# A change to a kernel

A Trainium2 kernel in raw Bass. Each change is traced through the code before it is run; then its result is given, and at the end why.

## The inputs

From the reference program:

~~~python
kernel_name = 'mk_hybrid_d1_jaxref_r8_379b2b'
~~~

The reference program's inputs, by name, type and shape:

~~~text
L0_attn_a_x: float32 [4, 512, 128]
L0_attn_a_Wq: float32 [128, 128]
L0_attn_a_Wk: float32 [128, 128]
L0_attn_a_Wv: float32 [128, 128]
L0_attn_a_Wo: float32 [128, 128]
L0_attn_a_bo: float32 [128]
L0_attn_b_A: float32 [256, 16]
L0_attn_b_Bm: float32 [256, 16]
L0_attn_b_Cm: float32 [16, 256]
L0_attn_b_Dv: float32 [256]
L0_attn_b_W_dt: float32 [256, 1]
L0_attn_b_conv_w: float32 [256, 1, 3]
L0_attn_b_W_in: float32 [512, 128]
L0_attn_b_W_out: float32 [128, 256]
L0_ffn_Wg: float32 [8, 128]
L0_ffn_bg: float32 [8]
L0_ffn_bias: float32 [8]
L0_ffn_W1: float32 [8, 512, 128]
L0_ffn_b1: float32 [8, 512]
L0_ffn_W2: float32 [8, 128, 512]
L0_ffn_b2: float32 [8, 128]
L0_ffn_Ws1: float32 [512, 128]
L0_ffn_bs1: float32 [512]
L0_ffn_Ws2: float32 [128, 512]
L0_ffn_bs2: float32 [128]
~~~

## The kernel

This version passes the check below. Parts that the changes do not touch are left out, as marked.

~~~python
from contextlib import ExitStack
import numpy as np
import concourse.bass as bass
from concourse import mybir
ALU = mybir.AluOpType
ACT = mybir.ActivationFunctionType
AX = mybir.AxisListType
F32 = mybir.dt.float32
F16 = mybir.dt.float16
I32 = mybir.dt.int32
BF16 = mybir.dt.bfloat16
P = 128
D = 128
B = 4
L = 512
TT = L // P
H = 16
HD = D // H
W2 = 64
MAX_AT = 6 * HD
E = 8
X = E + 1
F = 512
C = F // P
N = 16
ED = 256
# ... lines 27 to 30 left out
FFNS = 2
# ... lines 32 to 37 left out
PROBS = sum(L - P * j for j in range(TT))
# ... lines 39 to 48 left out
X_SCALE = 2.0 ** 12
# ... lines 50 to 54 left out
    order = [("xn", 0), ("qk", 0), ("v", 0), ("kT", 0, 0), ("qT", 0, 0), ("kT", 0, 1), ("qT", 0, 1)]
# ... lines 56 to 58 left out
        after = n + 1 < PAIRS
# ... lines 60 to 74 left out
                      5: [("kT", a + 1, 0), ("qT", a + 1, 0)], 6: [("kT", a + 1, 1), ("qT", a + 1, 1)]}.get(p, [])
    return order + [("w", QUADS - 1), ("at", B - 1), ("wo", B - 1)]
# ... lines 77 to 84 stand in the diff
BASE_AT = ROW_AT + NT
# ... lines 86 to 92 stand in the diff
    def of_shared(r, b):
        return [("su", r, b, c) for c in range(C)]
# ... lines 95 to 130 left out
AT = {unit: i for i, unit in enumerate(bank_order())}
def bank_of(unit):
# ... lines 133 to 140 stand in the diff
                        cos_in, sin_in, ident_dram, neg_eye_in, mask_qk_in, mask_kq_in, out):
    with ExitStack() as ctx:
        def sb(name, shape, dt=F32):
            return ctx.enter_context(nc.sbuf_tensor(name, shape, dt))
        def sem(name):
            return ctx.enter_context(nc.semaphore(name))
        ps = ctx.enter_context(nc.psum_tensor("ps", [P, 8, 512], F32))
# ... lines 148 to 155 left out
        gate_rows = sb("gate_rows", [2, TT, E])
        a_mat = sb("a_mat", [P, 2, N])
        bm = sb("bm", [P, 2, N])
        cm = sb("cm", [N, ED])
# ... lines 160 to 167 stand in the diff
        ident16 = sb("ident16", [P, P], BF16)
        neg_eye = sb("neg_eye", [P, 2, P], BF16)
# ... lines 170 to 176 left out
        x_all = sb("x_all", [P, B, TT, D])
        bias_rows = sb("bias_rows", [P, F], BF16)
        grids = sb("grids", [P, GRIDS])
        counts = sb("counts", [P, 2, P], BF16)
        ident_f16 = sb("ident_f16", [P, P], F16)
        stats = sb("stats", [P, TT, 6])
        mean_sum = sb("mean_sum", [P, TT])
        mean_dif = sb("mean_dif", [P, TT])
        sq_sum = sb("sq_sum", [P, TT])
        mean = sb("mean", [P, TT])
        spacer = sb("spacer", [P, 1])
        var_eps = sb("var_eps", [P, TT])
# ... lines 189 to 191 left out
        qk_sb = sb("qk_sb", [P, TT, 2 * D])
        xout = qk_sb[:, 0:2, :].rearrange("p a (b d) -> p (a b) d", d=D)
        rope_c = sb("rope_c", [P, TT, 2 * D])
# ... lines 195 to 200 left out
        heads_arena = sb("heads_arena", [P, 8192])
# ... lines 202 to 204 left out
        probs = sb("probs", [P, 2, 2, PROBS])
# ... lines 206 to 218 left out
        two_rows = sb("two_rows", [P, TT, 2])
        row_sum = sb("row_sum", [P, TT])
        idx = sb("idx", [P, FFNS, B, TT, 2], I32)
        of_row = sb("of_row", [P, TT, 2, E])
        wts_raw = sb("wts_raw", [P, TT, 2])
        wts = sb("wts", [P, FFNS, B, TT, 2])
# ... lines 225 to 227 left out
        expert_of = sb("expert_of", [P, NT])
        tiles_past = sb("tiles_past", [P, NT])
        first_row = sb("first_row", [P, NT])
# ... lines 231 to 236 stand in the diff
        tops_part = sb("tops_part", [P, 2 * PIECES])
# ... lines 238 to 247 left out
        def part(t, at, shape, dt=F32):
            size = int(np.prod(shape)) * (1 if dt == F32 else 2) // (1 if dt == F32 else 4)
            names = " ".join("abcd"[:len(shape)])
# ... lines 251 to 274 stand in the diff
        diff = part(q_words, 2048, [2, L])
        decay, step = (q_words[0:N, 3072 + L * i:3072 + L * (i + 1)] for i in range(2))
        k_words = k_tok[:].rearrange("p t h w -> p (t h w)").bitcast(F32)
        u_in = k_words[0:N, 0:L]
# ... lines 279 to 292 stand in the diff
        consts_in = sem("consts_in")
        ident_in = sem("ident_in")
        ffn_in = sem("ffn_in")
        scan_in = sem("scan_in")
        pads_set = sem("pads_set")
# ... lines 298 to 318 left out
        bias_added = sem("bias_added")
# ... lines 320 to 326 stand in the diff
        rows_ready = sem("rows_ready")
        x16_ready = sem("x16_ready")
# ... lines 329 to 331 left out
        scattered = [sem(f"scattered{b}") for b in range(B)]
        map_ready = sem("map_ready")
        bias_ready = sem("bias_ready")
        own_high_ready = sem("own_high_ready")
        own_low_ready = sem("own_low_ready")
        xg_loaded = [sem(f"xg_loaded{i}") for i in range(XG)]
        high_t_ready = sem("high_t_ready")
        low_t_ready = sem("low_t_ready")
        y_stored = [sem(f"y_stored{i}") for i in range(YT)]
        gathered = [sem(f"gathered{i}") for i in range(2)]
        combined = sem("combined")
# ... lines 343 to 355 left out
                      (mask_kq, mask_kq_in), (wo, wo_in), (bo, bo_in)]
# ... lines 357 to 363 stand in the diff
        def whole_row(t):
            return t.rearrange("p e f -> p (e f)" if len(t.shape) == 3 else "p e c d -> p (e c d)")
# ... lines 366 to 378 left out
        def _(sp):
            sp.dma_start(x_all[:, 0], x_dram[0]).then_inc(x_loaded[0], 16)
            sp.dma_start(ident[:], ident_dram).then_inc(ident_in, 16)
            for dst, src in attn_loads:
                sp.dma_start(whole(dst), src).then_inc(consts_in, 16)
            sp.dma_start(x_all[:, 1], x_dram[1]).then_inc(x_loaded[1], 16)
            for dst, src in ffn_loads:
                sp.dma_start(whole(dst), src).then_inc(ffn_in, 16)
            for b in (2, 3):
# ... lines 388 to 418 stand in the diff
                sp.wait_ge(combined, B + b + 1)
                sp.dma_start(out_dram[b], x_all[:, b]).then_inc(out_stored, 16)
            sp.wait_ge(out_stored, 16 * B)
        @block.gpsimd
        def _(pool):
            def inverse_root(n):
# ... lines 425 to 431 stand in the diff
            nc.gpsimd.memset(q_tok[:].bitcast(I32), 0)
            nc.gpsimd.memset(k_tok[:].bitcast(I32), 0).then_inc(pads_set, 1)
            pool.wait_ge(pads_set, 2)
            nc.gpsimd.memset(k_tok[:, :, :, MAX_AT:MAX_AT + 2], -1.0).then_inc(pads_set, 1)
            nc.gpsimd.memset(v_tok[:], 0.0).then_inc(pads_set, 1)
            pool.wait_ge(pads_set, 4)
            nc.gpsimd.memset(v_tok[:, :, :, :, HD:HD + 1], 1.0).then_inc(pads_set, 1)
# ... lines 439 to 448 left out
            def link(ins):
                steps[0] += 1
                ins.then_inc(pool_step, 1)
                pool.wait_ge(pool_step, steps[0])
# ... lines 453 to 493 left out
            for a in range(1, B):
# ... lines 495 to 498 left out
                if a == 1:
                    pool.wait_ge(tops_found, 1)
                    nc.gpsimd.partition_all_reduce(bounds[:, 0:3], tops[:, 0:3], P,
                                                   bass.bass_isa.ReduceOp.max).then_inc(bounds_ready, 1)
            norms = [B]
            def next_root():
                inverse_root(norms[0])
# ... lines 506 to 566 stand in the diff
                if i >= 2:
                    scatter(1, i - 2)
# ... lines 569 to 576 stand in the diff
                act.wait_ge(slot_full[slot_of(unit)], filled(unit))
# ... lines 578 to 647 left out
            nc.scalar.copy(wa[:], ps[0:N, of, 0:1]).then_inc(bank_free[of], 1)
            of = take2(("sw",))
            nc.scalar.copy(step_w[:], ps[:, of, 0:STEP_AT + N]).then_inc(bank_free[of], 1)
            def tokens_T(r, b):
                g = r * B + b
                of = take2(("gx", r, b))
                if g >= 2:
                    act.wait_ge(x16_ready, g - 1)
                nc.scalar.copy(xnT2[:, b % 2, :], ps[:, of, :]).then_inc(bank_free[of], 1)
# ... lines 657 to 667 stand in the diff
                    of = take2(("su", r, b, c))
                    if c == 0 and g >= 1:
                        act.wait_ge(own_low_ready, 2 * g)
                    nc.scalar.activation(hid[:, c, :], ps[:, of, :], ACT.Gelu, bias=b1[:, E * C + c:E * C + c + 1],
                                         scale=up_back[:]).then_inc(bank_free[of], 1)
                    if c % 2 == 1:
                        act.wait_ge(bank_free[of], count_of(("su", r, b, c)))
                        act.wait_ge(bank_free[bank_of(("su", r, b, c - 1))], count_of(("su", r, b, c - 1)))
                        if g >= 1:
                            before = ("sd", (g - 1) // B, (g - 1) % B)
                            act.wait_ge(bank_full[bank_of(before)], count_of(before))
                        two = slice(c - 1, c + 1)
                        nc.scalar.activation(hid16[:, 0, two], hid[:, two], ACT.Identity,
                                             scale=hid_scale[:]).then_inc(own_high_ready, 1)
            def route_T(r, b):
                g = r * B + b
                of = take2(("rt", r, b))
                if g >= 1:
                    before = ("ba", (g - 1) // B, (g - 1) % B)
                    act.wait_ge(bank_full[bank_of(before)], count_of(before))
                nc.scalar.copy(routeT[:], ps[0:X, of, :]).then_inc(bank_free[of], 1)
            def tiles(r):
                for s in range(NT):
                    n = r * NT + s
                    of = take2(("up", r, s))
                    if n >= HT:
                        act.wait_ge(low_t_ready, n - HT + 1)
                    nc.scalar.activation(hid_t[:, n % HT, :], ps[:, of, :], ACT.Gelu, scale=up_back[:]).then_inc(bank_free[of], 1)
                    act.wait_ge(bank_free[of], count_of(("up", r, s)))
                    if n >= HT:
                        before = ("dn", (n - HT) // NT, (n - HT) % NT)
                        act.wait_ge(bank_full[bank_of(before)], count_of(before))
                    nc.scalar.activation(hid16_t[:, n % HT, 0, :], hid_t[:, n % HT, :], ACT.Identity,
                                         scale=hid_scale[:]).then_inc(high_t_ready, 1)
# ... lines 702 to 753 left out
        def _(pe):
# ... lines 755 to 923 left out
            def give2(unit):
                assert AT[unit] == given[0], unit
                given[0] += 1
                if AT[unit] >= BANKS:
                    pe.wait_ge(bank_free[bank_of(unit)], count_of(unit) - 1)
                return bank_of(unit)
            def read2(unit):
                pe.wait_ge(bank_free[bank_of(unit)], count_of(unit))
            def full(unit, mm):
                mm.then_inc(bank_full[bank_of(unit)], 1)
            to = give2(("wa",))
            for c in range(2):
                mm = pe.matmul(ps[0:N, to, 0:1], a_mat[:, c, :], wdt[:, c:c + 1], start=(c == 0), stop=(c == 1))
# ... lines 937 to 942 stand in the diff
            def tokens_T(r, b):
                g = r * B + b
                to = give2(("gx", r, b))
                for t in range(TT):
                    pe.wait_ge(xf_ready, g * TT + t + 1)
                    mm = pe.transpose(ps[:, to, t * P:(t + 1) * P], xf[:, b % 2, t, :], ident[:])
                full(("gx", r, b), mm)
# ... lines 950 to 955 stand in the diff
                    mm = pe.matmul(ps[:, to, t * E:(t + 1) * E], xnT2[:, b % 2, t * P:(t + 1) * P], wg[:], start=False,
# ... lines 957 to 999 left out
            def tiles(r):
                pe.wait_ge(map_ready, r + 1)
                pe.wait_ge(bias_ready, 1)
# ... lines 1003 to 1012 stand in the diff
                    to = give2(("up", r, s))
                    for c in range(C):
                        pe.matmul(ps[:, to, c * P:(c + 1) * P], bias_rows[:, c * P:(c + 1) * P],
                                  which[:, s:s + 1].broadcast_to([P, P]), start=(c == 0), stop=False, skip_group_check=True)
                    read2(("tr", r, s))
                    for c in range(C):
                        for w, v in PRODUCTS:
                            mm = pe.matmul(ps[:, to, c * P:(c + 1) * P],
                                           w1[:, w, bass.ds(expert[s], 1), c * P:(c + 1) * P].rearrange("p o f -> p (o f)"),
                                           xgT[:, (r * NT + s) % GT, v, :], start=False, stop=(v == 1), skip_group_check=True)
                    full(("up", r, s), mm)
                def down(s):
                    n = r * NT + s
                    to = give2(("dn", r, s))
                    pe.wait_ge(low_t_ready, n + 1)
                    for c in range(C):
                        for k, (w, v) in enumerate(PRODUCTS):
                            mm = pe.matmul(ps[:, to, 0:D], hid16_t[:, n % HT, v, c * P:(c + 1) * P],
                                           w2[:, w, bass.ds(expert[s], 1), c, :].rearrange("p o d -> p (o d)"),
                                           start=(c == 0 and k == 0), stop=(c == C - 1 and k == 2))
                    full(("dn", r, s), mm)
                for k in range(NT + LAG):
                    if k < NT:
                        turn(k)
                    if 1 <= k <= NT:
                        up(k - 1)
                    if k >= LAG:
                        down(k - LAG)
# ... lines 1041 to 1045 left out
                full(("sx", b), mm)
            def scan_project(b):
# ... lines 1048 to 1054 stand in the diff
                for name, k in (("xs", 2), ("xc", 0)):
                    for c in range(2):
# ... lines 1057 to 1108 left out
        def _(dve):
            class Links:
                def __init__(self, semaphore):
                    self.semaphore, self.n = semaphore, 0
                def __call__(self, ins):
                    self.n += 1
                    ins.then_inc(self.semaphore, 1)
                    dve.wait_ge(self.semaphore, self.n)
            pre_link = Links(pre_step)
            core_link = Links(core_step)
            post_link = Links(post_step)
# ... lines 1120 to 1126 stand in the diff
                mean_e, sq_e, mean_o, sq_o = (stats[:, :, i] for i in (1, 2, 4, 5))
                nc.vector.tensor_tensor(mean_sum[:], mean_e, mean_o, ALU.add)
# ... lines 1129 to 1136 stand in the diff
                for t in range(TT):
                    nc.vector.tensor_scalar(to[:, t, :], src[:, t, :], mean[:, t:t + 1], rstd[:, t:t + 1],
                                            ALU.subtract, ALU.mult).then_inc(ready, 1)
            def rope_first():
                of = take(("qk", 0))
                even, odd = slice(0, HD, 2), slice(1, HD, 2)
                for t in range(TT):
# ... lines 1144 to 1150 left out
                    for to, part in ((even, odd), (odd, even)):
                        ins = nc.vector.tensor_tensor(s_to[:, :, :, to], qk[:, :, :, part], all_heads(sin, to), ALU.mult)
# ... lines 1153 to 1310 left out
            def tokens(r, b):
                g = r * B + b
                if g >= 2:
                    before = ("gx", (g - 2) // B, (g - 2) % B)
                    dve.wait_ge(bank_full[bank_of(before)], count_of(before))
                    dve.wait_ge(rows_ready, g - 1)
                next_apply(x_all[:, b], xf[:, b % 2], xf_ready)
            def tokens_split(r, b):
                g = r * B + b
                dve.wait_ge(bank_free[bank_of(("gx", r, b))], count_of(("gx", r, b)))
# ... lines 1321 to 1329 stand in the diff
                dve.wait_ge(bank_free[bank_of(("gg", r, b))], count_of(("gg", r, b)))
                for t in range(TT):
                    ins = nc.vector.max(best[:, t, :], sc[:, t, :])
# ... lines 1333 to 1335 left out
                for t in range(TT):
                    ins = nc.vector.match_replace(left[:, t, :], taken[:, t, :], sc[:, t, :], -2.0)
                post_link(ins)
                if g >= 1:
                    for name in ("gr", "rt"):
                        before = (name, (g - 1) // B, (g - 1) % B)
# ... lines 1342 to 1346 left out
            def place(r, b):
# ... lines 1348 to 1352 left out
                post_link(nc.vector.tensor_tensor(rows_of[:], earlier[:, 0:TT], filled_rows[:].unsqueeze(1).broadcast_to([P, TT, E]),
                                                  ALU.add))
                nc.vector.tensor_tensor(filled_rows[:], earlier[:, TT], filled_rows[:], ALU.add).then_inc(bank_free[of], 1)
                post_link(nc.vector.tensor_tensor(rows_of[:], rows_of[:], sel[:], ALU.mult))
# ... lines 1357 to 1362 stand in the diff
                post_link(nc.vector.tensor_tensor(of_row[:], of_row[:], route[:, :, 0:E].unsqueeze(2).broadcast_to([P, TT, 2, E]),
                                                  ALU.mult))
                post_link(nc.vector.tensor_reduce(wts_raw[:], of_row[:], AX.X, ALU.add))
                post_link(nc.vector.tensor_scalar(wts[:, r, b], wts_raw[:], down_back[:], None, ALU.mult))
            def map_tiles(r):
                dve.wait_ge(bank_free[bank_of(("gr", r, B - 1))], count_of(("gr", r, B - 1)))
# ... lines 1369 to 1375 left out
                post_link(nc.vector.tensor_reduce(expert_of[:], past[:], AX.X, ALU.add))
                post_link(nc.vector.tensor_tensor(past[:], past[:], tiles_of[:].unsqueeze(1).broadcast_to([P, NT, E]), ALU.mult))
                post_link(nc.vector.tensor_reduce(tiles_past[:], past[:], AX.X, ALU.add))
# ... lines 1379 to 1384 stand in the diff
            def shared_low(r, b):
                g = r * B + b
                for half in range(2):
                    two = slice(2 * half, 2 * half + 2)
                    dve.wait_ge(own_high_ready, g * 2 + half + 1)
                    nc.vector.scalar_tensor_tensor(hid16[:, 1, two], hid[:, two], hid_scale[:], hid16[:, 0, two], ALU.mult,
                                                   ALU.subtract).then_inc(own_low_ready, 1)
            def shared_add(r, b):
# ... lines 1393 to 1398 left out
                nc.vector.tensor_tensor(x_flat, ps[:, of, :], x_flat, ALU.add).then_inc(bank_free[of], 1)
                dve.wait_ge(bank_free[of], count_of(("ba", r, b)))
            def tiles(r):
                def turned(s):
                    n = r * NT + s
                    of = take2(("tr", r, s))
                    if n >= GT:
                        before = ("up", (n - GT) // NT, (n - GT) % NT)
# ... lines 1407 to 1423 stand in the diff
                    if 1 <= k - 1 <= NT:
                        low(k - 2)
                    if k >= LAG:
# ... lines 1427 to 1436 stand in the diff
                ins.then_inc(combined, 1)
                dve.wait_ge(combined, r * B + b + 1)
            def scan_apply(b):
                if b >= 2:
                    dve.wait_ge(residual_ready, b - 1)
                    dve.wait_ge(bank_full[bank_of(("sx", b - 2))], count_of(("sx", b - 2)))
# ... lines 1443 to 1454 left out
            def scan_conv(b):
                for c in range(2):
                    dve.wait_ge(centre_ready, b * 2 + c + 1)
                    ins = nc.vector.scalar_tensor_tensor(xcv[:, b % 2, c, 1:L], ps[:, bank_of(("xc", b, c)), 0:L - 1], conv[:, c, 0:1],
                                                         xcv[:, b % 2, c, 1:L], ALU.mult, ALU.add)
                post_link(ins)
                for c in range(2):
                    of = bank_of(("xc", b, c))
                    ins = nc.vector.scalar_tensor_tensor(xcv[:, b % 2, c, 0:L - 1], ps[:, of, 1:L], conv[:, c, 2:3],
                                                         xcv[:, b % 2, c, 0:L - 1], ALU.mult, ALU.add).then_inc(bank_free[of], 1)
            def scan_y(b):
# ... lines 1466 to 1474 left out
                for c in range(2):
                    dve.wait_ge(bank_free[bank_of(("xc", b, c))], count_of(("xc", b, c)))
                    ins = nc.vector.tensor_tensor(diff[:, c, :], xcv[:, b % 2, c, :], y[:, c, :], ALU.subtract)
                ins.then_inc(diff_ready, 1)
                dve.wait_ge(diff_ready, b + 1)
            def scan_z(b):
                for c in range(2):
                    dve.wait_ge(gate_ready, b * 2 + c + 1)
                    post_link(nc.vector.tensor_tensor(diff[:, c, :], diff[:, c, :], gate[:, c, :], ALU.mult))
                    if b >= 1:
                        dve.wait_ge(bank_full[bank_of(("mo", b - 1))], count_of(("mo", b - 1)))
                    nc.vector.tensor_tensor(z[:, c, :], diff[:, c, :], y[:, c, :], ALU.add).then_inc(z_ready, 1)
            def scan_add(b):
                of = take2(("mo", b))
                dve.wait_ge(residual_ready, b + 1)
                x_flat = x_all[:, b].rearrange("p t d -> p (t d)")
                nc.vector.tensor_tensor(x_flat, ps[:, of, :], x_flat, ALU.add).then_inc(bank_free[of], 1)
# ... lines 1492 to 1500 stand in the diff
                    place(0, i - 1)
# ... lines 1502 to 1509 left out
            for i in range(B + 2):
# ... lines 1511 to 1527 left out
                if i >= 2:
# ... lines 1529 to 1535 stand in the diff
                    tokens(1, i - 1)
# ... lines 1537 to 1540 left out
def shape_constants():
# ... lines 1542 to 1545 left out
    scale = np.array([1.0 / HD, 1.0])[:, None]
# ... lines 1547 to 1549 left out
    def halves(a):
        return np.tile(a.reshape(2, W2, P).transpose(1, 0, 2), (2, 1, 1)).astype(mybir.dt.np(BF16))
    later = np.arange(P)[None, :] > np.arange(P)[:, None]
    rows = np.arange(P)
    grids = np.zeros((P, GRIDS), np.float32)
    grids[:, 0:TILES_OF] = P * np.arange(TILES_OF)
    grids[:, S_AT:S_AT + NT] = np.arange(NT)
    grids[:, ROW_AT:ROW_AT + NT] = P * np.arange(NT)
    grids[:, BASE_AT:BASE_AT + E] = B * L * np.arange(E)
# ... lines 1559 to 1564 stand in the diff
        "neg_eye": halves(NEG_ROOT * np.eye(P)),
        "mask_qk": halves(-NEG_ROOT * later), "mask_kq": halves(-NEG_ROOT * later.T),
    }
def kernel(**inputs):
# ... lines 1569 to 1575 left out
    arrays = {
# ... lines 1577 to 1595 left out
        "b1e": np.tile(a["L0_ffn_b1"], (3, 1)),
# ... lines 1597 to 1608 left out
~~~

## The check

Each version is built for the chip and then run in the instruction-level simulator with its race detector on. The run must end, and the outputs must be finite and agree with the reference within bounds. A version can fail by a data race, a semaphore race, a deadlock, NaN or inf, wrong values, a read of memory that it has not written, or a refusal by the build. The simulator fills memory that was never written with NaN and refuses most reads of bytes that still belong to an earlier tile.

## Change 1, to the kernel above

~~~diff
--- before.py
+++ after.py
@@ -77,8 +77,10 @@
 TURN = {unit: i for i, unit in enumerate(ring_order())}
 NT = 2 * B * L // P + E - 1
 ROWS = 17 * 1024
+ROW = 2 * D + 4
+RESULTS = 2 * B * L + 4 * P
 TILES_OF = B * L // P
-XG, GT, HT, YT = 4, 3, 3, 4
+XG, GT, HT, YT = 7, 3, 3, 4
 LAG = 3
 S_AT = TILES_OF
 ROW_AT = S_AT + NT
@@ -86,7 +88,9 @@
 ONES_AT = BASE_AT + E
 MOD_AT = ONES_AT + E
 PART_AT = MOD_AT + 1
-GRIDS = PART_AT + 3
+TOK_AT = PART_AT + 3
+FILL_AT = TOK_AT + B * TT
+GRIDS = FILL_AT + ROW
 BANKS = 8
 def bank_order():
     order = [("wa",), ("sw",)]
@@ -133,8 +137,6 @@
     return AT[unit] % BANKS
 def count_of(unit):
     return AT[unit] // BANKS + 1
-def uses(r, s, of, n):
-    return r * len(range(s % of, n, of)) + s // of + 1
 def hybrid_block_kernel(nc, x_in, wqkv_in, wo_in, bo_in, w1_in, b1_in, w2_in, b2_in, wg_in, gate_rows_in,
                         a_in, bm_in, cm_in, dv_in, wdt_in, conv_in, win_in, win_rows_in, wout_in, b1e_in, grids_in,
                         counts_in,
@@ -160,8 +162,6 @@
         dv = sb("dv", [P, 2])
         wdt = sb("wdt", [P, 2])
         conv = sb("conv", [P, 2, K])
-        win_rows = sb("win_rows", [P, 2, D])
-        wout = sb("wout", [P, 2, D])
         cos = sb("cos", [P, TT, 2, HD])
         sin = sb("sin", [P, TT, 2, HD])
         ident = sb("ident", [P, P])
@@ -231,6 +231,8 @@
         which = sb("which", [P, NT], BF16)
         tile_expert = sb("tile_expert", [P, NT], I32)
         tile_row = sb("tile_row", [P, NT], I32)
+        list_end = sb("list_end", [P, NT])
+        goes_to = sb("goes_to", [P, YT], I32)
         arena = sb("arena", [P, 2 * X * F])
         w1_raw = arena[:, 0:X * F].rearrange("p (e f) -> p e f", e=X)
         w2_raw = arena[:, X * F:2 * X * F].rearrange("p (e c d) -> p e c d", e=X, c=C)
@@ -251,24 +253,24 @@
             sizes = dict(zip("abcd", shape))
             flat = t[:, at:at + size]
             return (flat if dt == F32 else flat.bitcast(dt)).rearrange(f"p ({names}) -> p {names}", **sizes)
+        probs_words = probs[:].rearrange("p a b c -> p (a b c)")
         xf = part(heads_arena, 0, [2, TT, D])
         xnT2 = part(heads_arena, 1024, [2, L])
-        xrow = part(heads_arena, 2048, [2, TT, 2, D], F16)
+        xrow = part(probs_words, 3584, [2, TT, ROW], F16)
+        xrow_words = probs_words[:, 3584:3584 + TT * ROW].rearrange("p (a t w) -> p a t w", a=2, t=TT)
         x16T = part(heads_arena, 3072, [2, 2, L], F16)
         xsf = part(heads_arena, 4096, [2, TT, D])
         xsT = part(heads_arena, 5120, [2, L])
         xs = part(heads_arena, 6144, [2, 2, L])
         hid = part(arena, 0, [C, L])
         hid16 = part(arena, 2048, [2, C, L], F16)
-        yg = part(arena, 4096, [2, 2, TT, D])
-        xg = part(arena, 6144, [XG, 2 * D], F16)
+        yg = part(arena, 4096, [2, TT, 2, D])
         xgT = part(arena, 6656, [GT, 2, P], F16)
         hid_t = part(arena, 7040, [HT, F])
         y_t = part(arena, 8576, [YT, D])
-        probs_words = probs[:].rearrange("p a b c -> p (a b c)")
         xcv = part(probs_words, 0, [2, 2, L])
         hid16_t = part(probs_words, 2048, [HT, 2, F], F16)
-        bias_tmp = probs_words[:, 3584:5120]
+        bias_tmp = heads_arena[:, 2048:3072]
         q_words = q_tok[:].rearrange("p a t h w -> p (a t h w)").bitcast(F32)
         y = part(q_words, 0, [2, L])
         gate = part(q_words, 1024, [2, L])
@@ -279,14 +281,18 @@
         state = k_words[0:N, L:3 * L].rearrange("p (a l) -> p a l", a=2)
         bias_parts = k_words[:, 3 * L:4 * L].bitcast(BF16).rearrange("p (a f) -> p a f", a=2)
         win = rope_c[:].rearrange("p t d -> p (t d)")[:, 0:2 * ED]
+        win_rows, wout = (rope_c[:].rearrange("p t d -> p (t d)")[:, i:i + 2 * D].rearrange("p (c d) -> p c d", c=2)
+                          for i in (2 * ED, 2 * ED + 2 * D))
         b1e = rope_s[:].rearrange("p t d -> p (t d)")[0:3 * E, 0:F]
         v_words = v_tok[:].rearrange("p a t h w -> p (a t h w)")
+        qk_words = qk_sb[:].rearrange("p t d -> p (t d)")
         z = part(v_words, 0, [2, L])
-        xf_scaled = part(v_words, 1024, [TT, D])
+        xg = part(qk_words, 0, [XG, ROW], F16)
+        xg_words = qk_words[:, 0:XG * ROW // 2].rearrange("p (a w) -> p a w", a=XG)
         over = part(v_words, 1536, [E, TILES_OF])
         past = part(v_words, 1536 + E * TILES_OF, [NT, E])
-        rows_dram = nc.dram_tensor("rows_dram", [ROWS, 2 * D], F16, kind="Internal")
-        y_dram = nc.dram_tensor("y_dram", [ROWS, D], F32, kind="Internal")
+        rows_dram = [nc.dram_tensor(f"rows_dram{r}", [ROWS, ROW // 2], I32, kind="Internal") for r in range(FFNS)]
+        y_dram = nc.dram_tensor("y_dram", [RESULTS, D], F32, kind="Internal")
         slot_full = [sem(f"slot_full{s}") for s in range(RING)]
         slot_free = [sem(f"slot_free{s}") for s in range(RING)]
         x_loaded = [sem(f"x_loaded{b}") for b in range(B)]
@@ -320,7 +326,8 @@
         bank_full = [sem(f"bank_full{i}") for i in range(BANKS)]
         bank_free = [sem(f"bank_free{i}") for i in range(BANKS)]
         late_in = sem("late_in")
-        zero_set = sem("zero_set")
+        goes_to_ready = sem("goes_to_ready")
+        scale_rows_ready = sem("scale_rows_ready")
         zeroed = sem("zeroed")
         post_step = sem("post_step")
         xf_ready = sem("xf_ready")
@@ -357,7 +364,7 @@
         ffn_loads = [(wg, wg_in), (gate_rows, gate_rows_in), (w1_raw, w1_in),
                      (b1, b1_in), (w2_raw, w2_in), (b2, b2_in), (grids, grids_in), (counts, counts_in)]
         scan_loads = [(a_mat, a_in), (bm, bm_in), (cm, cm_in), (dv, dv_in), (wdt, wdt_in), (conv, conv_in),
-                      (win_rows, win_rows_in), (wout, wout_in)]
+                      ]
         block = ctx.enter_context(nc.Block())
         def whole(t):
             return t[:] if not isinstance(t, bass.AP) else t
@@ -388,31 +395,33 @@
                 sp.dma_start(x_all[:, b], x_dram[b]).then_inc(x_loaded[b], 16)
             for dst, src in scan_loads:
                 sp.dma_start(whole(dst), src).then_inc(scan_in, 16)
-            sp.wait_ge(zero_set, 1)
-            for dram, zeros in ((rows_dram, bias_rows[:].bitcast(F16)), (y_dram, bias_rows[:].bitcast(F32))):
-                sp.dma_start(dram.ap().rearrange("(n p k) d -> p n (k d)", p=P, k=2),
-                             zeros.unsqueeze(1).broadcast_to([P, ROWS // (2 * P), zeros.shape[1]])).then_inc(zeroed, 16)
+            sp.wait_ge(ffn_in, 16 * len(ffn_loads))
+            fill = grids[:, FILL_AT:FILL_AT + ROW].bitcast(I32)
+            for r in range(FFNS):
+                sp.dma_start(rows_dram[r].ap().rearrange("(n p k) d -> p n (k d)", p=P, k=2),
+                             fill.unsqueeze(1).broadcast_to([P, ROWS // (2 * P), ROW])).then_inc(zeroed, 16)
             sp.wait_ge(slot_free[slot_of(("wo", B - 1))], filled(("wo", B - 1)))
             sp.dma_start(win, win_in).then_inc(late_in, 16)
+            sp.dma_start(win_rows, win_rows_in).then_inc(late_in, 16)
+            sp.dma_start(wout, wout_in).then_inc(late_in, 16)
             sp.dma_start(b1e, b1e_in).then_inc(late_in, 16)
             def tiles(r):
-                def load(s):
-                    sp.wait_ge(bank_full[bank_of(("tr", r, s - XG))], count_of(("tr", r, s - XG))) if s >= XG else None
-                    row = sp.value_load(tile_row[0:1, s:s + 1], min_val=0, max_val=ROWS - P)
-                    sp.dma_start(xg[:, s % XG, :], rows_dram.ap()[bass.ds(row, P), :]).then_inc(xg_loaded[s % XG], 16)
-                def store(s):
-                    sp.wait_ge(bank_free[bank_of(("dn", r, s))], count_of(("dn", r, s)))
-                    row = sp.value_load(tile_row[0:1, s:s + 1], min_val=0, max_val=ROWS - P)
-                    sp.dma_start(y_dram.ap()[bass.ds(row, P), :], y_t[:, s % YT, :]).then_inc(y_stored[s % YT], 16)
                 sp.wait_ge(map_ready, r + 1)
                 for b in range(B):
                     sp.wait_ge(scattered[b], 16 * 2 * TT * (r + 1))
-                for s in range(XG):
-                    load(s)
                 for s in range(NT):
-                    if s + XG < NT:
-                        load(s + XG)
-                    store(s)
+                    n = r * NT + s
+                    if n >= XG:
+                        sp.wait_ge(goes_to_ready, n - XG + 1)
+                    row = sp.value_load(tile_row[0:1, s:s + 1], min_val=0, max_val=ROWS - P)
+                    sp.dma_start(xg_words[:, n % XG, :].bitcast(I32), rows_dram[r].ap()[bass.ds(row, P), :]).then_inc(xg_loaded[n % XG], 16)
+                for q in range(YT):
+                    sp.wait_ge(y_stored[q], 16 * len(range(q, (r + 1) * NT, YT)))
+                for b in range(B):
+                    if (r, b) >= (0, 2):
+                        sp.wait_ge(combined, r * B + b - 1)
+                    sp.dma_start(yg[:, b % 2], y_dram.ap()[2 * L * b:2 * L * (b + 1), :].rearrange("(t p k) d -> p t k d", t=TT, k=2)
+                                 ).then_inc(gathered[b % 2], 16)
             tiles(0)
             tiles(1)
             for b in range(B):
@@ -425,7 +434,7 @@
                 pool.wait_ge(var_ready, n + 1)
                 nc.gpsimd.tensor_tensor(rstd[:], var_eps[:], minus_half[:], ALU.pow).then_inc(rstd_ready, 1)
             nc.gpsimd.memset(minus_half[:], -0.5).then_inc(pads_set, 1)
-            nc.gpsimd.memset(bias_rows[:].bitcast(I32), 0).then_inc(zero_set, 1)
+            nc.gpsimd.memset(bias_rows[:].bitcast(I32), 0)
             nc.gpsimd.memset(ones[:], 1.0)
             pool.wait_ge(pads_set, 1)
             inverse_root(0)
@@ -506,61 +515,57 @@
                 norms[0] += 1
             def bias_table():
                 pool.wait_ge(scales_ready, 1)
-                pool.wait_ge(late_in, 32)
-                pool.wait_ge(zeroed, 32)
+                pool.wait_ge(late_in, 64)
                 rows = slice(0, 3 * E)
-                scaled, rest, part = (bias_tmp[rows, i * F:(i + 1) * F] for i in range(3))
+                scaled, rest = (bias_tmp[rows, i * F:(i + 1) * F] for i in range(2))
                 high, low = bias_parts[rows, 0, :], bias_parts[rows, 1, :]
                 link(nc.gpsimd.tensor_scalar(scaled, b1e, up_scale[rows], X_SCALE, ALU.mult, ALU.mult))
                 link(nc.gpsimd.tensor_copy(high, scaled))
                 link(nc.gpsimd.tensor_tensor(rest, scaled, high, ALU.subtract))
                 link(nc.gpsimd.tensor_copy(low, rest))
                 link(nc.gpsimd.tensor_tensor(rest, rest, low, ALU.subtract))
-                nc.gpsimd.tensor_scalar(part, high, grids[rows, PART_AT:PART_AT + 1], None, ALU.mult)
+                link(nc.gpsimd.tensor_scalar(rest, rest, grids[rows, PART_AT + 2:PART_AT + 3], None, ALU.mult))
                 link(nc.gpsimd.tensor_scalar(scaled, low, grids[rows, PART_AT + 1:PART_AT + 2], None, ALU.mult))
-                link(nc.gpsimd.tensor_tensor(part, part, scaled, ALU.add))
-                link(nc.gpsimd.tensor_scalar(rest, rest, grids[rows, PART_AT + 2:PART_AT + 3], None, ALU.mult))
-                nc.gpsimd.tensor_tensor(bias_rows[rows, :], part, rest, ALU.add).then_inc(bias_ready, 1)
+                link(nc.gpsimd.tensor_tensor(rest, rest, scaled, ALU.add))
+                link(nc.gpsimd.tensor_scalar(scaled, high, grids[rows, PART_AT:PART_AT + 1], None, ALU.mult))
+                nc.gpsimd.tensor_tensor(bias_rows[rows, :], rest, scaled, ALU.add).then_inc(bias_ready, 1)
             def split_rows(r, b):
                 g = r * B + b
                 pool.wait_ge(xf_ready, TT * (g + 1))
                 if g >= 2:
                     pool.wait_ge(scattered[(b - 2) % B], 16 * 2 * TT * ((g - 2) // B + 1))
-                high, low = (xrow[:, b % 2, :, k, :] for k in range(2))
-                link(nc.gpsimd.tensor_scalar(high, xf[:, b % 2], X_SCALE, None, ALU.mult))
-                link(nc.gpsimd.tensor_scalar(xf_scaled[:], xf[:, b % 2], X_SCALE, None, ALU.mult))
-                nc.gpsimd.tensor_tensor(low, xf_scaled[:], high, ALU.subtract).then_inc(rows_ready, 1)
+                high, low = (xrow[:, b % 2, :, k * D:(k + 1) * D] for k in range(2))
+                link(nc.gpsimd.tensor_copy(high, xf[:, b % 2]))
+                nc.gpsimd.tensor_tensor(low, xf[:, b % 2], high, ALU.subtract).then_inc(rows_ready, 1)
             def scatter(r, b):
                 g = r * B + b
                 pool.wait_ge(idx_ready, g + 1)
                 pool.wait_ge(rows_ready, g + 1)
                 for t in range(TT):
                     for k in range(2):
-                        nc.gpsimd.indirect_dma_start(rows_dram.ap(), bass.IndirectOffsetOnAxis(ap=idx[:, r, b, t, k:k + 1], axis=0),
-                                                     xrow[:, b % 2, t].rearrange("p k d -> p (k d)"), None).then_inc(scattered[b], 16)
-            def gather(r, b):
-                if b == 0:
-                    for q in range(YT):
-                        pool.wait_ge(y_stored[q], 16 * (r + 1) * len(range(q, NT, YT)))
-                if (r, b) >= (0, 2):
-                    pool.wait_ge(combined, r * B + b - 1)
-                for k in range(2):
-                    for t in range(TT):
-                        nc.gpsimd.indirect_dma_start(yg[:, b % 2, k, t, :], None, y_dram.ap(),
-                                                     bass.IndirectOffsetOnAxis(ap=idx[:, r, b, t, k:k + 1], axis=0)
-                                                     ).then_inc(gathered[b % 2], 16)
+                        nc.gpsimd.indirect_dma_start(rows_dram[r].ap(), bass.IndirectOffsetOnAxis(ap=idx[:, r, b, t, k:k + 1], axis=0),
+                                                     xrow_words[:, b % 2, t, :].bitcast(I32), None).then_inc(scattered[b], 16)
+            def tiles(r):
+                for s in range(NT):
+                    n = r * NT + s
+                    pool.wait_ge(goes_to_ready, n + 1)
+                    pool.wait_ge(bank_free[bank_of(("dn", r, s))], count_of(("dn", r, s)))
+                    nc.gpsimd.indirect_dma_start(y_dram.ap(), bass.IndirectOffsetOnAxis(ap=goes_to[:, n % YT:n % YT + 1], axis=0),
+                                                 y_t[:, n % YT, :], None).then_inc(y_stored[n % YT], 16)
             for i in range(B + 1):
                 if i < B:
                     next_root()
-                if i == 0:
-                    bias_table()
                 if i < B:
                     split_rows(0, i)
+                if i == 1:
+                    pool.wait_ge(zeroed, 32)
                 if i >= 1:
                     scatter(0, i - 1)
+                if i == 1:
+                    bias_table()
+            tiles(0)
             for i in range(B + 2):
                 if i < B:
-                    gather(0, i)
                     next_root()
                     pool.wait_ge(xsf_ready, TT * (i + 1))
                     nc.gpsimd.tensor_tensor(x_all[:, i], x_all[:, i], xsf[:, i % 2], ALU.add).then_inc(residual_ready, 1)
@@ -569,8 +574,7 @@
                 if 1 <= i <= B:
                     next_root()
                     split_rows(1, i - 1)
-            for b in range(B):
-                gather(1, b)
+            tiles(1)
         @block.scalar
         def _(act):
             def take(unit):
@@ -657,11 +661,10 @@
             def gates(r, b):
                 g = r * B + b
                 of = take2(("gg", r, b))
-                act.wait_ge(pads_set, 6)
                 if g >= 2:
                     act.wait_ge(route_ready, g - 1)
                 nc.scalar.activation(score[:, b % 2, :, 0:E], ps[:, of, 0:TT * E].rearrange("p (t e) -> p t e", t=TT),
-                                     ACT.Sigmoid).then_inc(bank_free[of], 1)
+                                     ACT.Sigmoid, scale=1.0 / X_SCALE).then_inc(bank_free[of], 1)
             def shared_hidden(r, b):
                 g = r * B + b
                 for c in range(C):
@@ -937,6 +940,7 @@
             full(("wa",), mm)
             to = give2(("sw",))
             pe.wait_ge(wb_ready, 1)
+            pe.wait_ge(late_in, 64)
             for c in range(2):
                 mm = pe.matmul(ps[:, to, 0:STEP_AT + N], win_rows[:, c, :], step_inner[:, c, :], start=(c == 0), stop=(c == 1))
             full(("sw",), mm)
@@ -950,6 +954,7 @@
             def gates(r, b):
                 to = give2(("gg", r, b))
                 read2(("gx", r, b))
+                pe.wait_ge(scale_rows_ready, 1)
                 pe.matmul(ps[:, to, 0:TT * E], ones[:], gate_rows[:].rearrange("r t e -> r (t e)"), start=True,
                           stop=False, skip_group_check=True)
                 for t in range(TT):
@@ -1003,10 +1008,11 @@
                 expert = {}
                 def turn(s):
                     to = give2(("tr", r, s))
-                    pe.wait_ge(xg_loaded[s % XG], 16 * uses(r, s, XG, NT))
+                    n = r * NT + s
+                    pe.wait_ge(xg_loaded[n % XG], 16 * (n // XG + 1))
                     half = ps[:, to, 0:P].bitcast(F16)
                     for v in range(2):
-                        mm = pe.transpose(half[:, v * P:(v + 1) * P], xg[:, s % XG, v * D:(v + 1) * D], ident_f16[:])
+                        mm = pe.transpose(half[:, v * P:(v + 1) * P], xg[:, n % XG, v * D:(v + 1) * D], ident_f16[:])
                     full(("tr", r, s), mm)
                 def up(s):
                     expert[s] = pe.value_load(tile_expert[0:1, s:s + 1], min_val=0, max_val=E)
@@ -1048,7 +1054,7 @@
                 to = give2(("dt", b))
                 read2(("sx", b))
                 read2(("wa",))
-                pe.wait_ge(late_in, 32)
+                pe.wait_ge(late_in, 64)
                 read2(("sw",))
                 mm = pe.matmul(ps[0:STEP_AT + N, to, :], step_w[:], xsT[:, b % 2, :], start=True, stop=True)
                 full(("dt", b), mm)
@@ -1120,7 +1126,7 @@
             def take(unit):
                 dve.wait_ge(slot_full[slot_of(unit)], filled(unit))
                 return bank(unit)
-            def norm_stats(src, link):
+            def norm_stats(src, link, scale=1.0):
                 for t in range(TT):
                     ins = nc.vector.bn_stats(stats[:, t, :], src[:, t, :])
                 link(ins)
@@ -1129,8 +1135,8 @@
                 nc.vector.tensor_tensor(mean_dif[:], mean_e, mean_o, ALU.subtract)
                 link(nc.vector.scalar_tensor_tensor(sq_sum[:], sq_e, D * EPS, sq_o, ALU.add, ALU.add))
                 nc.vector.tensor_scalar(mean[:], mean_sum[:], 0.5, None, ALU.mult)
-                link(nc.vector.scalar_tensor_tensor(mean_dif[:], mean_dif[:], 0.25, mean_dif[:], ALU.mult, ALU.mult))
-                nc.vector.scalar_tensor_tensor(var_eps[:], sq_sum[:], 1.0 / D, mean_dif[:], ALU.mult,
+                link(nc.vector.scalar_tensor_tensor(mean_dif[:], mean_dif[:], 0.25 / scale ** 2, mean_dif[:], ALU.mult, ALU.mult))
+                nc.vector.scalar_tensor_tensor(var_eps[:], sq_sum[:], 1.0 / (D * scale ** 2), mean_dif[:], ALU.mult,
                                                ALU.add).then_inc(var_ready, 1)
             def norm_apply(n, src, to, ready):
                 dve.wait_ge(rstd_ready, n + 1)
@@ -1321,9 +1327,9 @@
                 if g >= 2:
                     before = ("su", (g - 2) // B, (g - 2) % B, C - 1)
                     dve.wait_ge(bank_full[bank_of(before)], count_of(before))
-                post_link(nc.vector.tensor_scalar(x16T[:, b % 2, 0, :], xnT2[:, b % 2, :], X_SCALE, None, ALU.mult))
-                nc.vector.scalar_tensor_tensor(x16T[:, b % 2, 1, :], xnT2[:, b % 2, :], X_SCALE, x16T[:, b % 2, 0, :],
-                                               ALU.mult, ALU.subtract).then_inc(x16_ready, 1)
+                post_link(nc.vector.tensor_copy(x16T[:, b % 2, 0, :], xnT2[:, b % 2, :]))
+                nc.vector.tensor_tensor(x16T[:, b % 2, 1, :], xnT2[:, b % 2, :], x16T[:, b % 2, 0, :],
+                                        ALU.subtract).then_inc(x16_ready, 1)
             def choose(r, b):
                 g = r * B + b
                 sc = score[:, b % 2]
@@ -1357,6 +1363,10 @@
                 nc.vector.tensor_reduce(two_rows[:, :, 1], rows_of[:], AX.X, ALU.max)
                 post_link(nc.vector.tensor_reduce(row_sum[:], rows_of[:], AX.X, ALU.add))
                 post_link(nc.vector.tensor_tensor(two_rows[:, :, 0], row_sum[:], two_rows[:, :, 1], ALU.subtract))
+                if g >= 2:
+                    dve.wait_ge(scattered[(b - 2) % B], 16 * 2 * TT * ((g - 2) // B + 1))
+                nc.vector.tensor_copy(xrow_words[:, b % 2, :, D], two_rows[:, :, 1])
+                nc.vector.tensor_copy(xrow_words[:, b % 2, :, D + 1], grids[:, TOK_AT + b * TT:TOK_AT + (b + 1) * TT])
                 nc.vector.tensor_copy(idx[:, r, b], two_rows[:]).then_inc(idx_ready, 1)
                 post_link(nc.vector.tensor_tensor(of_row[:], rows_of[:].unsqueeze(2).broadcast_to([P, TT, 2, E]),
                                                   two_rows[:].unsqueeze(3).broadcast_to([P, TT, 2, E]), ALU.is_equal))
@@ -1379,6 +1389,7 @@
                 post_link(nc.vector.scalar_tensor_tensor(first_row[:], expert_of[:], float(B * L), grids[:, ROW_AT:ROW_AT + NT],
                                                          ALU.mult, ALU.add))
                 post_link(nc.vector.scalar_tensor_tensor(first_row[:], tiles_past[:], -float(P), first_row[:], ALU.mult, ALU.add))
+                nc.vector.tensor_scalar(list_end[:], expert_of[:], float(B * L), float(B * L), ALU.mult, ALU.add)
                 nc.vector.tensor_scalar(which[:], expert_of[:], grids[:, MOD_AT:MOD_AT + 1], None, ALU.is_equal)
                 nc.vector.tensor_copy(tile_expert[:], expert_of[:])
                 nc.vector.tensor_copy(tile_row[:], first_row[:]).then_inc(map_ready, 1)
@@ -1407,17 +1418,21 @@
                         dve.wait_ge(bank_full[bank_of(before)], count_of(before))
                     nc.vector.tensor_copy(xgT[:, n % GT].rearrange("p v s -> p (v s)"),
                                           ps[:, of, 0:P].bitcast(F16)).then_inc(bank_free[of], 1)
+                    if n >= YT:
+                        dve.wait_ge(y_stored[n % YT], 16 * (n // YT))
+                    nc.vector.scalar_tensor_tensor(goes_to[:, n % YT:n % YT + 1], xg_words[:, n % XG, D:D + 1], list_end[:, s:s + 1],
+                                                   xg_words[:, n % XG, D + 1:D + 2], ALU.is_lt, ALU.add).then_inc(goes_to_ready, 1)
                 def low(s):
                     n = r * NT + s
                     dve.wait_ge(high_t_ready, n + 1)
                     nc.vector.scalar_tensor_tensor(hid16_t[:, n % HT, 1, :], hid_t[:, n % HT, :], hid_scale[:],
                                                    hid16_t[:, n % HT, 0, :], ALU.mult, ALU.subtract).then_inc(low_t_ready, 1)
                 def results(s):
+                    n = r * NT + s
                     of = take2(("dn", r, s))
-                    if r * NT + s >= YT:
-                        if s >= YT or r == 1:
-                            dve.wait_ge(y_stored[s % YT], 16 * (uses(r, s, YT, NT) - 1))
-                    nc.vector.tensor_copy(y_t[:, s % YT, :], ps[:, of, 0:D]).then_inc(bank_free[of], 1)
+                    if n >= YT:
+                        dve.wait_ge(y_stored[n % YT], 16 * (n // YT))
+                    nc.vector.tensor_copy(y_t[:, n % YT, :], ps[:, of, 0:D]).then_inc(bank_free[of], 1)
                 for k in range(NT + LAG):
                     if k < NT:
                         turned(k)
@@ -1427,10 +1442,10 @@
                         results(k - LAG)
             def combine(r, b):
                 x = x_all[:, b]
-                dve.wait_ge(gathered[b % 2], 16 * 2 * TT * (r * B // 2 + b // 2 + 1))
+                dve.wait_ge(gathered[b % 2], 16 * (r * B // 2 + b // 2 + 1))
                 for k in range(2):
                     for t in range(TT):
-                        ins = nc.vector.scalar_tensor_tensor(x[:, t, :], yg[:, b % 2, k, t, :], wts[:, r, b, t, k:k + 1], x[:, t, :],
+                        ins = nc.vector.scalar_tensor_tensor(x[:, t, :], yg[:, b % 2, t, k, :], wts[:, r, b, t, k:k + 1], x[:, t, :],
                                                              ALU.mult, ALU.add)
                     if k == 0:
                         post_link(ins)
@@ -1492,9 +1507,11 @@
                 dve.wait_ge(bank_free[of], count_of(("mo", b)))
             dve.wait_ge(slot_free[slot_of(("wo", B - 1))], filled(("wo", B - 1)))
             dve.wait_ge(scales_ready, 1)
+            dve.wait_ge(pads_set, 6)
+            nc.vector.tensor_scalar(gate_rows[:], gate_rows[:], X_SCALE, None, ALU.mult).then_inc(scale_rows_ready, 1)
             for i in range(B + 1):
                 if i < B:
-                    norm_stats(x_all[:, i], post_link)
+                    norm_stats(x_all[:, i], post_link, X_SCALE)
                     tokens(0, i)
                 if i >= 1:
                     choose(0, i - 1)
@@ -1529,7 +1546,7 @@
                     shared_low(1, i - 2)
                 if 1 <= i <= B:
                     scan_add(i - 1)
-                    norm_stats(x_all[:, i - 1], post_link)
+                    norm_stats(x_all[:, i - 1], post_link, X_SCALE)
                 if i >= 2:
                     shared_add(1, i - 2)
                 if 1 <= i <= B:
@@ -1559,6 +1576,9 @@
     grids[:, ONES_AT:ONES_AT + E] = 1.0
     grids[:, MOD_AT] = np.where(rows < 3 * E, rows % E, -1)
     grids[:, PART_AT:PART_AT + 3] = rows[:, None] // E == np.arange(3)[None, :]
+    grids[:, TOK_AT:TOK_AT + B * TT] = 2 * (rows[:, None] + P * np.arange(B * TT))
+    for k in range(2):
+        grids[:, FILL_AT + k * ROW // 2 + D + 1] = 2 * B * L + 4 * rows + 2 * k
     return {
         "grids": grids, "counts": np.stack([later, np.ones((P, P))], 1).astype(mybir.dt.np(BF16)),
         "cos": table(cos), "sin": table(sin), "ident": np.eye(P, dtype=np.float32),
~~~

### Trace

1. Hunks in order.
 - Constants: `ROW` = 260, `RESULTS` = 4608, `XG` 4 to 7; `TOK_AT`, `FILL_AT` and a wider `GRIDS`; `uses` removed.
 - Buffers: `win_rows`, `wout` into `rope_c`; `list_end`, `goes_to` added; `xrow` into `probs`, `bias_tmp` into `heads_arena`, `xg` into `qk_sb`; `yg` reordered; `xf_scaled` gone.
 - DRAM: two `rows_dram`; `y_dram` holds 4608 rows.
 - Semaphores: `zero_set` out, `goes_to_ready` and `scale_rows_ready` in.
 - SP: fill from `grids`, four `late_in` loads, tile loads and plain `yg` loads.
 - Pool: `bias_table` reordered and moved, `split_rows` copies, `tiles` scatters results, `gather` gone.
 - ACT: gate scale, `pads_set` wait removed. PE: waits, new `xg` slots.
 - DVE: scaled norm, row tags, `list_end`, `goes_to`, `gate_rows` scaling, new counts.

2. Sizes. `xrow`: 2·4·260 fp16 = 1040 words, at 3584..4624 of `probs`, which has 2·2·1280 = 5120. `hid16_t` ends at 2048+1536 = 3584, so they do not meet. `xg`: 7·130 = 910 words of `qk_sb`'s 1024. `win` takes 0..512 of `rope_c`, then 512..768 and 768..1024. `bias_tmp` takes 2048..3072, between `xnT2` and `x16T`. `yg` is 2048 words at 4096, ending at 6144. Named SBUF: 2048 bytes freed, 276·4 + 156 + 16 = 1276 added. Space shrinks.

3. Do the new homes still have old readers? `xrow` is first written by Pool after `xf_ready`; DVE reaches that only after `slot_full` of the last `wo`, and PE issued the probability matmuls before it. `xg` is loaded after `map_ready`, later still. `win_rows` and `wout` follow SP's wait on `slot_free` of `wo`, as `win` does. `xout` shares the first 512 words of `qk_sb`.

4. Who fills the fill row? `grids` comes through `ffn_in`; SP waits for all of that semaphore. The destination has 17408/256 = 68 blocks of [128, 260] words. Word 129 of row (p,k) is 4096+4p+2k and word 128 is 0. Pool waits `zeroed` 32, both DMAs, before the first `scatter`. Every loaded row is therefore written.

5. Tag logic. `place` writes the larger of a token's two rows to word 128 and 2·token to word 129. A tile of expert e has `list_end` = 2048(e+1). The copy at the smaller row sees a larger row at or above that end and gets 2·token; the other copy gets 2·token+1. That matches `two_rows[:, :, 1]` and k=1 in `wts`. Fillers give 0 < end, so at most 4606+1 = 4607, inside 4608. All integers are exact in fp32 and then cast to I32. The readback `"(t p k) d -> p t k d"` at 1024b gives row 1024b+256t+2p+k, the same token order.

6. Are the tags ordered with the scatter? The two copies precede the `idx` copy carrying `idx_ready`; the Trainium skill has VectorE as strict FIFO. `two_rows` is linked before being read. Reuse at g=4 (b=0) waits `scattered[2]` ≥ 128, the scatters of g=2. Pool writes fp16 columns 0..255 while DVE writes bytes 512..519 of each 520-byte row: interleaved but disjoint.

7. Tile loop slots. Loads n=0..6 are free; n=7 waits `goes_to_ready` 1. That instruction comes after DVE's `take2` of `tr`, so PE's transposes and DVE's own tag read are both covered. n=39: slot 39%7=4, waits for tile 32, that slot's last user; PE waits 16·6, with users 4,11,18,25,32,39. Correct.

8. Result slots. n=4 waits `y_stored[0]` ≥ 16, both before `goes_to` and before `y_t`. Could `turned(k)` stall for ever on tile k-4? `results(k-4)` runs at iteration k-1, and PE's `down(k-4)` likewise, so Pool's scatter is free to go first. n=39: slot 3 has users 3..35, nine, and 39//4 = 9. SP waits 16·len(range(q,39,4)). Last n=77: slot 1, 77//4=19 earlier users. No cycle.

9. Pool order. At i=1 `scatter(0,0)` needs `place(0,0)`, which DVE does in its i=1 trip after `tokens(0,1)`; Pool has already done that root. `bias_table` waits only for SP loads and the scales, and precedes `tiles(0)`, whose PE side needs `bias_ready`. `tiles(0)` ends before any second-phase root; DVE's `combine` needs SP, not Pool. No circular wait.

10. `yg` counts: one DMA of 16 per batch; `combine(1,0)` waits 16·3 on slot 0. SP for (1,0) waits `combined` 3, that is `combine(0,2)`, the slot's previous reader. (0,2) waits 1. Round 1 writes to `y_dram` follow all round 0 `combine` calls through DVE, hence SP's reads.

11. Do result scatters collide in `y_dram`? Token rows are unique. Filler rows are not: fill values repeat every 256 rows, so two unused tiles two apart both name the same 128 filler rows. The distance-4 wait leaves tile n-2 unordered, and the Trainium skill says two DMAs on one queue are not ordered. Depending on the expert counts, up to seven tail tiles are fillers, so such overlap is plausible. Those rows are ≥ 4096 and SP reads only 0..4095, so values cannot change. Whether the detector resolves indirect addresses is not shown: eight unordered scatters to `rows_dram` passed, but to distinct rows. This remains a real risk of a race report.

12. Scaling. Dividing `var_eps` by 2^24 multiplies `rstd` by 4096; EPS scales with it. `gate_rows` scaled by 2^12 and ACT's 1/X_SCALE cancel exactly. fp16 peak: sqrt(127)·4096 ≈ 46200 < 65504. `x16T` and `split_rows` drop their own factor, so downstream scales stand. The scan's statistics keep `scale=1.0` where not passed.

13. Moved waits. ACT lost `pads_set` 6, but DVE takes it before `scale_rows_ready`; PE waits that before `gg`, and ACT waits `bank_full` of `gg`. DVE's `gate_rows` read needs `ffn_in`; its own wait is in lines left out, with `scales_ready` before it.

14. `bias_table`: every rewrite of `rest` and `scaled` is linked; `low` and `high` are bf16 parts summed from smallest up. `bias_rows`' memset comes before many waited Pool steps, and the same cores own those partitions. `late_in` is 4·16 = 64 at Pool and PE, including PE's first `win_rows` read.

15. Operands: `scalar_tensor_tensor` on [P,1] with an fp32 pointer scalar and I32 output is legal SBUF work; indirect DMA stays on Pool. `list_end` is unlinked on DVE, but `turned` waits on PE, which waited `map_ready`.

16. Weighing. Buffers, counts, order and arithmetic close. The riskiest new access is the scatter through `goes_to`, closed for its slots by `dve.wait_ge(y_stored[n % YT], 16 * (n // YT))`; the leftover doubt is the shared filler rows of `y_dram`, which no one reads. A pass is expected, with a DRAM race as the most likely failure.

Verdict before the run: it passes the check (chance of passing: 69 in 100).

### Result

The version failed with a data race.

~~~text
RaceCondition: Single-core race (core 0)
WRITE(y_dram) without proper synchronization with prior op WRITE(y_dram) that updates y_stored0 to 160, but this WRITE only waited on y_stored0 >= 144. Both are SDMA packets (numbered per (queue, engine) ring, over the whole run, in the order their producers registered them): prior is packet #68 on SWDGE queue 0 (qPoolDynamic) engine 3; current is packet #69 on SWDGE queue 0 (qPoolDynamic) engine 3: same ring (engine 3), but no packet from #68 up to (not including) #69 carries DMB or WB, and a bit on the later packet itself orders nothing before it. Remedy: DMB or WB on the earlier packet (or  [cut]
Prior Instruction I-1763 :  PL DMACopy out=[dt.float32@y_dram_set:[[128, 4608], [1, 128]]] in=[dt.float32@arena_set+8576:[[9216, 128], [1, 128]], dt.int32@goes_to_set:[[4, 128], [1, 1]], R[Pool_last_index_1761]] queue=qPoolDynamic mode=Copy oob_is_err=True cce_op=AluOpType.bypass single_packet=False ant_dge_precooked=False  update:S[y_stored0]+=16
Current Instruction I-1768 :  PL DMACopy out=[dt.float32@y_dram_set:[[128, 4608], [1, 128]]] in=[dt.float32@arena_set+8704:[[9216, 128], [1, 128]], dt.int32@goes_to_set+1:[[4, 128], [1, 1]], R[Pool_last_index_1766]] queue=qPoolDynamic mode=Copy oob_is_err=True cce_op=AluOpType.bypass single_packet=False ant_dge_precooked=False  update:S[y_stored1]+=16
~~~

## Why change 1 failed

Another version passed the same check. Against the failing version (the hunks that bear on the fault; 4 others are left out):

~~~diff
--- before.py
+++ after.py
@@ -78,7 +78,8 @@
 NT = 2 * B * L // P + E - 1
 ROWS = 17 * 1024
 ROW = 2 * D + 4
-RESULTS = 2 * B * L + 4 * P
+SPARE = P * NT + 2
+RESULTS = SPARE + 2 * B * L
 TILES_OF = B * L // P
 XG, GT, HT, YT = 7, 3, 3, 4
 LAG = 3
@@ -89,7 +90,8 @@
 MOD_AT = ONES_AT + E
 PART_AT = MOD_AT + 1
 TOK_AT = PART_AT + 3
-FILL_AT = TOK_AT + B * TT
+SPARE_AT = TOK_AT + B * TT
+FILL_AT = SPARE_AT + NT
 GRIDS = FILL_AT + ROW
 BANKS = 8
 def bank_order():
@@ -546,12 +551,27 @@
                         nc.gpsimd.indirect_dma_start(rows_dram[r].ap(), bass.IndirectOffsetOnAxis(ap=idx[:, r, b, t, k:k + 1], axis=0),
                                                      xrow_words[:, b % 2, t, :].bitcast(I32), None).then_inc(scattered[b], 16)
             def tiles(r):
-                for s in range(NT):
+                def address(s):
                     n = r * NT + s
+                    pool.wait_ge(xg_loaded[n % XG], 16 * (n // XG + 1))
+                    if n >= YT:
+                        pool.wait_ge(y_stored[n % YT], 16 * (n // YT))
+                    link(nc.gpsimd.tensor_scalar(result_row[:, n % YT:n % YT + 1], xg_words[:, n % XG, D:D + 1], list_end[:, s:s + 1],
+                                                 xg_words[:, n % XG, D + 1:D + 2], ALU.is_lt, ALU.add))
+                    nc.gpsimd.tensor_scalar(goes_to[:, n % YT:n % YT + 1], result_row[:, n % YT:n % YT + 1],
+                                            grids[:, SPARE_AT + s:SPARE_AT + s + 1], None, ALU.max).then_inc(goes_to_ready, 1)
                     pool.wait_ge(goes_to_ready, n + 1)
+                def store(s):
+                    n = r * NT + s
                     pool.wait_ge(bank_free[bank_of(("dn", r, s))], count_of(("dn", r, s)))
                     nc.gpsimd.indirect_dma_start(y_dram.ap(), bass.IndirectOffsetOnAxis(ap=goes_to[:, n % YT:n % YT + 1], axis=0),
                                                  y_t[:, n % YT, :], None).then_inc(y_stored[n % YT], 16)
+                pool.wait_ge(map_ready, r + 1)
+                for k in range(NT + LAG):
+                    if k < NT:
+                        address(k)
+                    if k >= LAG:
+                        store(k - LAG)
             for i in range(B + 1):
                 if i < B:
                     next_root()
@@ -1576,9 +1592,8 @@
     grids[:, ONES_AT:ONES_AT + E] = 1.0
     grids[:, MOD_AT] = np.where(rows < 3 * E, rows % E, -1)
     grids[:, PART_AT:PART_AT + 3] = rows[:, None] // E == np.arange(3)[None, :]
-    grids[:, TOK_AT:TOK_AT + B * TT] = 2 * (rows[:, None] + P * np.arange(B * TT))
-    for k in range(2):
-        grids[:, FILL_AT + k * ROW // 2 + D + 1] = 2 * B * L + 4 * rows + 2 * k
+    grids[:, TOK_AT:TOK_AT + B * TT] = SPARE + 2 * (rows[:, None] + P * np.arange(B * TT))
+    grids[:, SPARE_AT:SPARE_AT + NT] = 2 + rows[:, None] + P * np.arange(NT)
     return {
         "grids": grids, "counts": np.stack([later, np.ones((P, P))], 1).astype(mybir.dt.np(BF16)),
         "cos": table(cos), "sin": table(sin), "ident": np.eye(P, dtype=np.float32),
~~~

The message settles which tiles collide: `y_stored0` reaching 160 is its tenth store, n=36, and `goes_to_set+1` is n=37. The ring count agrees: 32 `rows_dram` scatters plus 36 results make n=36 packet #68.

`grids[:, FILL_AT + k * ROW // 2 + D + 1] = 2 * B * L + 4 * rows + 2 * k` depends only on the row modulo 256, so two tiles of equal parity hold the same filler targets. Expert lists start at multiples of 2048 and unused tiles start at row 16384. The message does not print the rows; likely n=36 is expert 7's partly filled last tile at an even offset and n=37 the first unused tile. `y_stored[n % YT]` orders n behind n-4. DVE also runs `turned(n + LAG)`, which waits for store n-1, before `results(n)`, whose `bank_free` store n waits for; so most stores follow their neighbour. The last three tiles of a round (36 to 38 here) have no such `turned`, since `k < NT` fails, and the store of n=37 waits for nothing from the store of n=36. The message's rule, and the Trainium skill's on DMA, is that sharing a ring does not order two writes.

The repair leaves fill tags 0 and takes `ALU.max` with `2 + rows[:, None] + P * np.arange(NT)`: spare rows 2 to 4993, distinct per tile, below `SPARE` = 4994. That cures the overlap. Only the checker objects: the doubly written rows are 4096 and up, and SP reads 0 to 4095 of `y_dram`, so whichever write lands last, no output changes.

The trace in hindsight. Step 11 found the repeated filler rows and the missing order, then let the fault go as a doubt because "Those rows are ≥ 4096 and SP reads only 0..4095, so values cannot change". The check fails on an unordered write pair whether or not anyone reads it. Its "The distance-4 wait leaves tile n-2 unordered" is too broad: the wait in `turned(n + LAG)` puts store n behind store n-1 except for the last three tiles of a round, and the reported pair lies in that tail.

It also called the detector's handling of indirect rows "not shown". That was fair before the run: the passing kernel's eight unordered scatters per batch to distinct rows of `rows_dram` rule out a detector that takes the whole tensor for each, but not one that skips indirect writes. The message now shows that indirect writes are checked. In the passing kernel the `y_dram` stores used distinct 128-row blocks from `tile_row`, which protected them.

The step looked only at unused tiles "two apart". Those alternate parity, so they do not explain the reported neighbours 36 and 37. A partly filled expert tile followed by another list's tile was not considered, though `first_row` and the fill formula give it. The counts in the other steps recount correctly, and step 16 named a DRAM race as the most likely failure but, following step 11, still expected a pass.

To carry over. When padding rows of an indirect scatter get real targets, check that the targets differ across every pair of DMAs the slot semaphores leave in flight, including the partly filled tile beside the next list. Rows that nobody reads still count as a write race for this checker.
